# Deferring the MLP layers by one more pair and interleaving them with the one-hot selections, with gram banks spread over the second half

A Trainium2 kernel in raw Bass, reviewed for correctness before it was run.

## The reference

~~~python
import numpy as np
import jax
import jax.numpy as jnp
def _softmax(x, axis=-1):
    return jax.nn.softmax(x, axis=axis)
def _gelu(x):
    return jax.nn.gelu(x, approximate=True)
def _silu(x):
    return jax.nn.silu(x)
def _sigmoid(x):
    return jax.nn.sigmoid(x)
def _layernorm(x, axis=-1, eps=1e-05):
    m = jnp.mean(x, axis=axis, keepdims=True)
    v = jnp.var(x, axis=axis, keepdims=True)
    return (x - m) / jnp.sqrt(v + eps)
def _scatter_add(tgt, idx, src, axis=0):
    return tgt.at[idx].add(src)
def _segment_sum(src, seg, n):
    return jax.ops.segment_sum(src, seg, n)
kernel_name = 'mk_dlrm_tower_d1_rec_r8_e66ad3'
def setup_inputs(seed: int=0):
    np.random.seed(seed)
    _w = jnp.asarray
    def _rec_inputs():
        import jax
        import jax.numpy as jnp
        _tk = jax.random.key(seed)
        ids = jnp.stack([jax.random.randint(jax.random.fold_in(_tk, 200 + f), (2048,), 0, v, jnp.int32) for f, v in enumerate([12500, 1250, 1250, 1250, 1000, 1000, 1250, 12500, 12500, 125000, 12500, 1000, 1250, 1000, 12500, 12500, 1000, 1250, 1000, 12500, 1000, 1250, 1000, 1000, 12500, 1250])], axis=1)
        tbl_0 = 0.05 * jax.random.normal(jax.random.fold_in(_tk, 500 + 0), (12500, 128), jnp.float32)
        tbl_1 = 0.05 * jax.random.normal(jax.random.fold_in(_tk, 500 + 1), (1250, 128), jnp.float32)
        tbl_2 = 0.05 * jax.random.normal(jax.random.fold_in(_tk, 500 + 2), (1250, 128), jnp.float32)
        tbl_3 = 0.05 * jax.random.normal(jax.random.fold_in(_tk, 500 + 3), (1250, 128), jnp.float32)
        tbl_4 = 0.05 * jax.random.normal(jax.random.fold_in(_tk, 500 + 4), (1000, 128), jnp.float32)
        tbl_5 = 0.05 * jax.random.normal(jax.random.fold_in(_tk, 500 + 5), (1000, 128), jnp.float32)
        tbl_6 = 0.05 * jax.random.normal(jax.random.fold_in(_tk, 500 + 6), (1250, 128), jnp.float32)
        tbl_7 = 0.05 * jax.random.normal(jax.random.fold_in(_tk, 500 + 7), (12500, 128), jnp.float32)
        tbl_8 = 0.05 * jax.random.normal(jax.random.fold_in(_tk, 500 + 8), (12500, 128), jnp.float32)
        tbl_9 = 0.05 * jax.random.normal(jax.random.fold_in(_tk, 500 + 9), (125000, 128), jnp.float32)
        tbl_10 = 0.05 * jax.random.normal(jax.random.fold_in(_tk, 500 + 10), (12500, 128), jnp.float32)
        tbl_11 = 0.05 * jax.random.normal(jax.random.fold_in(_tk, 500 + 11), (1000, 128), jnp.float32)
        tbl_12 = 0.05 * jax.random.normal(jax.random.fold_in(_tk, 500 + 12), (1250, 128), jnp.float32)
        tbl_13 = 0.05 * jax.random.normal(jax.random.fold_in(_tk, 500 + 13), (1000, 128), jnp.float32)
        tbl_14 = 0.05 * jax.random.normal(jax.random.fold_in(_tk, 500 + 14), (12500, 128), jnp.float32)
        tbl_15 = 0.05 * jax.random.normal(jax.random.fold_in(_tk, 500 + 15), (12500, 128), jnp.float32)
        tbl_16 = 0.05 * jax.random.normal(jax.random.fold_in(_tk, 500 + 16), (1000, 128), jnp.float32)
        tbl_17 = 0.05 * jax.random.normal(jax.random.fold_in(_tk, 500 + 17), (1250, 128), jnp.float32)
        tbl_18 = 0.05 * jax.random.normal(jax.random.fold_in(_tk, 500 + 18), (1000, 128), jnp.float32)
        tbl_19 = 0.05 * jax.random.normal(jax.random.fold_in(_tk, 500 + 19), (12500, 128), jnp.float32)
        tbl_20 = 0.05 * jax.random.normal(jax.random.fold_in(_tk, 500 + 20), (1000, 128), jnp.float32)
        tbl_21 = 0.05 * jax.random.normal(jax.random.fold_in(_tk, 500 + 21), (1250, 128), jnp.float32)
        tbl_22 = 0.05 * jax.random.normal(jax.random.fold_in(_tk, 500 + 22), (1000, 128), jnp.float32)
        tbl_23 = 0.05 * jax.random.normal(jax.random.fold_in(_tk, 500 + 23), (1000, 128), jnp.float32)
        tbl_24 = 0.05 * jax.random.normal(jax.random.fold_in(_tk, 500 + 24), (12500, 128), jnp.float32)
        tbl_25 = 0.05 * jax.random.normal(jax.random.fold_in(_tk, 500 + 25), (1250, 128), jnp.float32)
        _rk = jax.random.fold_in(_tk, 7)
        r_dense_features = -0.000520686 + 1.00062 * jax.random.normal(jax.random.fold_in(_rk, 101), (2048, 128), jnp.float32)
        W_top1 = 0.0405887 * jax.random.normal(jax.random.fold_in(_tk, 801), (607, 512), jnp.float32)
        W_top2 = 0.0441942 * jax.random.normal(jax.random.fold_in(_tk, 802), (512, 256), jnp.float32)
        W_top3 = 0.0625 * jax.random.normal(jax.random.fold_in(_tk, 803), (256, 1), jnp.float32)
        b_top1 = jnp.zeros((512,), jnp.float32)
        b_top2 = jnp.zeros((256,), jnp.float32)
        return (r_dense_features, ids, tbl_0, tbl_1, tbl_2, tbl_3, tbl_4, tbl_5, tbl_6, tbl_7, tbl_8, tbl_9, tbl_10, tbl_11, tbl_12, tbl_13, tbl_14, tbl_15, tbl_16, tbl_17, tbl_18, tbl_19, tbl_20, tbl_21, tbl_22, tbl_23, tbl_24, tbl_25, W_top1, b_top1, W_top2, b_top2, W_top3)
    r_dense_features, ids, tbl_0, tbl_1, tbl_2, tbl_3, tbl_4, tbl_5, tbl_6, tbl_7, tbl_8, tbl_9, tbl_10, tbl_11, tbl_12, tbl_13, tbl_14, tbl_15, tbl_16, tbl_17, tbl_18, tbl_19, tbl_20, tbl_21, tbl_22, tbl_23, tbl_24, tbl_25, W_top1, b_top1, W_top2, b_top2, W_top3 = _rec_inputs()
    def _L0_rec_setup():
        import jax, jax.numpy as jnp
        import numpy as np
        F = 26
        B, D = (2048, 128)
        _IU0, _IU1 = np.triu_indices(F + 1, k=1)
        _IU0 = jnp.asarray(_IU0)
        _IU1 = jnp.asarray(_IU1)
        key = jax.random.key(seed)
        k1, k2 = jax.random.split(key)
        dense_features = jax.random.normal(k1, (B, D), dtype=jnp.float32)
        sparse_features = jax.random.normal(k2, (B, F, D), dtype=jnp.float32)
        return {'dense_features': dense_features, 'sparse_features': sparse_features}
    _L0_rec_all = _L0_rec_setup()
    _L0_rec_in = {k: v for k, v in _L0_rec_all.items() if k in ()}
    del _L0_rec_all
    return {'r_dense_features': r_dense_features, 'ids': ids, 'tbl_0': tbl_0, 'tbl_1': tbl_1, 'tbl_2': tbl_2, 'tbl_3': tbl_3, 'tbl_4': tbl_4, 'tbl_5': tbl_5, 'tbl_6': tbl_6, 'tbl_7': tbl_7, 'tbl_8': tbl_8, 'tbl_9': tbl_9, 'tbl_10': tbl_10, 'tbl_11': tbl_11, 'tbl_12': tbl_12, 'tbl_13': tbl_13, 'tbl_14': tbl_14, 'tbl_15': tbl_15, 'tbl_16': tbl_16, 'tbl_17': tbl_17, 'tbl_18': tbl_18, 'tbl_19': tbl_19, 'tbl_20': tbl_20, 'tbl_21': tbl_21, 'tbl_22': tbl_22, 'tbl_23': tbl_23, 'tbl_24': tbl_24, 'tbl_25': tbl_25, 'W_top1': W_top1, 'b_top1': b_top1, 'W_top2': W_top2, 'b_top2': b_top2, 'W_top3': W_top3}
def reference(r_dense_features, ids, tbl_0, tbl_1, tbl_2, tbl_3, tbl_4, tbl_5, tbl_6, tbl_7, tbl_8, tbl_9, tbl_10, tbl_11, tbl_12, tbl_13, tbl_14, tbl_15, tbl_16, tbl_17, tbl_18, tbl_19, tbl_20, tbl_21, tbl_22, tbl_23, tbl_24, tbl_25, W_top1, b_top1, W_top2, b_top2, W_top3):
    import jax
    import jax.numpy as jnp
    def _L0_rec_ref(dense_features, sparse_features):
        import jax, jax.numpy as jnp
        import numpy as np
        F = 26
        B, D = (2048, 128)
        _IU0, _IU1 = np.triu_indices(F + 1, k=1)
        _IU0 = jnp.asarray(_IU0)
        _IU1 = jnp.asarray(_IU1)
        combined = jnp.concatenate([dense_features[:, None, :], sparse_features], axis=1)
        interactions = jnp.einsum('bfd,bgd->bfg', combined, combined)
        interactions_flat = interactions[:, _IU0, _IU1]
        return jnp.concatenate([dense_features, interactions_flat], axis=1)
    e = jnp.stack([tbl_0[ids[:, 0]], tbl_1[ids[:, 1]], tbl_2[ids[:, 2]], tbl_3[ids[:, 3]], tbl_4[ids[:, 4]], tbl_5[ids[:, 5]], tbl_6[ids[:, 6]], tbl_7[ids[:, 7]], tbl_8[ids[:, 8]], tbl_9[ids[:, 9]], tbl_10[ids[:, 10]], tbl_11[ids[:, 11]], tbl_12[ids[:, 12]], tbl_13[ids[:, 13]], tbl_14[ids[:, 14]], tbl_15[ids[:, 15]], tbl_16[ids[:, 16]], tbl_17[ids[:, 17]], tbl_18[ids[:, 18]], tbl_19[ids[:, 19]], tbl_20[ids[:, 20]], tbl_21[ids[:, 21]], tbl_22[ids[:, 22]], tbl_23[ids[:, 23]], tbl_24[ids[:, 24]], tbl_25[ids[:, 25]]], axis=1)
    z = _L0_rec_ref(r_dense_features, e)
    z = z.reshape(z.shape[0], -1)
    h = jnp.concatenate([z, r_dense_features], axis=1)
    h = jnp.maximum(h @ W_top1 + b_top1, 0.0)
    h = jnp.maximum(h @ W_top2 + b_top2, 0.0)
    y = h @ W_top3
    return y
_drawn_inputs = setup_inputs
def setup_inputs(seed=0):
    import zlib
    import numpy as np
    out = dict(_drawn_inputs(seed))
    spreads = {'b_top1': (0.0, 0.1), 'b_top2': (0.0, 0.1)}
    factors = {}
    for name, (base, spread) in spreads.items():
        noise = np.random.default_rng([zlib.crc32(name.encode()), seed]).standard_normal(out[name].shape)
        drawn = base * np.exp(spread * noise) if base else spread * noise
        out[name] = jnp.asarray(drawn.astype(out[name].dtype))
    for name, factor in factors.items():
        out[name] = (out[name] * factor).astype(out[name].dtype)
    return out
~~~

## The kernel before

This version passed the check below.

~~~python
from contextlib import ExitStack
import concourse.bass as bass
from concourse import mybir
F32 = mybir.dt.float32
I32 = mybir.dt.int32
U32 = mybir.dt.uint32
F32R = mybir.dt.float32r
ALU = mybir.AluOpType
ACT = mybir.ActivationFunctionType
B, D, F = 2048, 128, 26
C = F + 1
T = 128
PAIR = 2 * T
NP = B // PAIR
N1, N2 = 512, 256
QUAD = 4
GS = T // 4
COLS = 2
EACH = 4 // COLS
WIDE = 128 // COLS
BLK = EACH * C
BLKC = EACH * F
GB = 8
NG = GS // GB
NH = NG // 2
RISE = WIDE * (COLS - 1) + BLK
HALF = C // 2
RPC = 9
KP = RPC * HALF
NCH = C * HALF // KP
M1, M2 = N1 // 128, N2 // 128
SEL = 9
VS = 1000
VC = -(-VS // 128)
VP = VS // VC
SPRAY = VP // 16 * 16
RAW = 6
ORDER = list(range(RAW, SEL)) + list(range(RAW))
RING = 3
EARLY = 2
FIRST = 3
PARTS = (0, 2, 5, SEL)
NGATHER = F - SEL
QUADS = [range(k, min(k + QUAD, NGATHER)) for k in range(0, NGATHER, QUAD)]
NQ = len(QUADS)
HIGH = -(1 << 12)
def feature_order(sizes):
    last = [n for n in range(F) if sizes[n] == VS][-SEL:]
    return [n for n in range(F) if n not in last] + last
def pair_rows():
    rows = [C * p + k for p in range(C - 1) for k in range(HALF)]
    return rows + list(range(HALF, 2 * HALF))
def selections(q, first, second):
    if first:
        starts = [0] + [FIRST + p * (SEL - FIRST) // (NQ - 1) for p in range(NQ)]
        return range(starts[q], starts[q + 1])
    n, early = NQ, EARLY if second else 1
    if not second:
        q, n = q - 1, n - 1
        if q < 0:
            return range(0)
    return range(early + q * (SEL - early) // n, early + (q + 1) * (SEL - early) // n)
def program(nc, x_t, ids, ids_t, tables, w_dense, w_pairs, b1, w2, b2, w3, out):
    ctx = ExitStack()
    with ctx:
        def sb(name, shape, dt=F32):
            return ctx.enter_context(nc.sbuf_tensor(name, shape, dt))
        def ps(name):
            return ctx.enter_context(nc.psum_tensor(name, [128, 512], F32))
        def sem(name):
            return ctx.enter_context(nc.semaphore(name))
        square = nc.dram_tensor("square", (C * F, PAIR), F32, kind="Internal").ap()
        ident = sb("ident", [128, 128])
        index = sb("index", [T, 2 * NP * F], I32)
        rows = [sb(f"rows{a}", [T, NGATHER, D]) for a in range(2)]
        feats = [sb(f"feats{a}", [D, GS, 4, C]) for a in range(2)]
        both_prods = sb("prods", [128, 2 * BLKC * GS])
        prods = [both_prods[:, a * BLKC * GS:(a + 1) * BLKC * GS].rearrange("p (c g) -> p c g", c=BLKC)
                 for a in range(2)]
        pairs_h2 = sb("pairs_h2", [128, (NCH + M2) * PAIR])
        pairs = pairs_h2[0:KP, 0:NCH * PAIR].rearrange("p (c s) -> p c s", c=NCH)
        h2 = pairs_h2[:, NCH * PAIR:].rearrange("p (m s) -> p m s", m=M2)
        weights = sb("weights", [128, (NCH + 1) * N1 + M1 * N2])
        wpairs = weights[0:KP, 0:NCH * N1].rearrange("p (c n) -> p c n", c=NCH)
        wdense = weights[:, NCH * N1:(NCH + 1) * N1]
        w2s = weights[:, (NCH + 1) * N1:].rearrange("p (k n) -> p k n", k=M1)
        ids_all = [sb(f"ids_all{b}", [128, SEL, PAIR], I32) for b in range(2)]
        row_of = sb("row_of", [128, VC], I32)
        onehot = [sb(f"onehot{k}", [128, VC, PAIR], F32R) for k in range(RING)]
        high = [sb(f"high{k}", [128, VC, D], F32R) for k in range(SEL)]
        low = [sb(f"low{k}", [128, VC, D], F32R) for k in range(SEL)]
        dense = sb("dense", [D, B])
        h1 = sb("h1", [128, M1, PAIR])
        masked = h1.rearrange("p m s -> p (m s)").rearrange("p (c d) -> p c d", c=VC)
        wagain = pairs_h2[:, NCH * PAIR:]
        w3s = sb("w3s", [128, M2])
        b1s = sb("b1s", [128, M1])
        b2s = sb("b2s", [128, M2])
        y = sb("y", [T, B // T])
        spare = sb("spare", [128, VC * D])
        homes = [both_prods[:, k * VC * D:(k + 1) * VC * D] for k in range(3)]
        homes += [pairs_h2[:, 0:VC * D], weights[:, 0:VC * D], weights[:, VC * D:2 * VC * D],
                  weights[:, 2 * VC * D:], dense[:, B - VC * D:], spare[:, :]]
        piece = [homes[ORDER.index(k)].rearrange("p (c d) -> p c d", c=VC) for k in range(SEL)]
        p_turn = [ps(f"p_turn{k}") for k in range(2)]
        p_pair = ctx.enter_context(nc.psum_tensor("p_gram", [128, 2, 512], F32))
        p_gram = [p_pair[:, k, :] for k in range(2)]
        p_sel = [ps(f"p_sel{k}") for k in range(2)]
        p_mlp = ps("p_mlp")
        p_rows = ps("p_rows")
        def bank1(m, tail):
            return (p_turn + p_sel)[m] if tail else p_mlp
        def bank2(m, tail):
            return p_gram[m] if tail else p_mlp
        s_zero = sem("s_zero")
        s_ident = sem("s_ident")
        s_row_of = sem("s_row_of")
        s_rows_kept = sem("s_rows_kept")
        s_first_dense = sem("s_first_dense")
        s_dense = sem("s_dense")
        s_weights = sem("s_weights")
        s_late = sem("s_late")
        s_wdense = sem("s_wdense")
        s_table = [sem(f"s_table{k}") for k in range(SEL)]
        s_masked = sem("s_masked")
        s_high = sem("s_high")
        s_low = sem("s_low")
        s_index = sem("s_index")
        s_rows = [[sem(f"s_rows{a}_{q}") for q in range(NQ)] for a in range(2)]
        s_turned = sem("s_turned")
        s_feats = sem("s_feats")
        s_fdense = sem("s_fdense")
        s_ids_all = [sem(f"s_ids_all{b}") for b in range(2)]
        s_first_ids = [sem(f"s_first_ids{n}") for n in range(len(PARTS) - 2)] + [s_ids_all[0]]
        s_onehot = sem("s_onehot")
        s_sel = sem("s_sel")
        s_fsel = sem("s_fsel")
        s_gram = sem("s_gram")
        s_prods = sem("s_prods")
        s_stored = [sem(f"s_stored{a}") for a in range(2)]
        s_pairs = sem("s_pairs")
        s_last = [sem(f"s_last{c}") for c in range(NCH)]
        s_h1 = sem("s_h1")
        s_h1r = sem("s_h1r")
        s_h2 = sem("s_h2")
        s_h2r = sem("s_h2r")
        s_y = sem("s_y")
        s_yr = sem("s_yr")
        s_out = sem("s_out")
        s_passed = sem("s_passed")
        def store_quarter(queue, a, js):
            for j in js:
                dst = square.rearrange("(f g) s -> f g s", g=F)
                lo = a * T + j * GS
                at, part = WIDE * (j // EACH) + C * (j % EACH), F * (j % EACH)
                queue.dma_start(dst[:, :, lo:lo + GS], prods[a][at:at + C, part:part + F, :]).then_inc(s_stored[a], 16)
        def load_chunks(queue, tiles, chunks):
            at, n = tiles[0] * T, len(tiles) * T
            for c in chunks:
                done = s_last[min(c, NCH - 1)] if tiles == (1,) else s_pairs
                k = min(RPC, C - 1 - c * RPC)
                if c < NCH:
                    src = bass.AP(square.tensor, C * RPC * c * PAIR + at,
                                  [[C * PAIR, k], [PAIR, HALF], [1, n]])
                    queue.dma_start(pairs[0:k * HALF, c, at:at + n], src).then_inc(done, 16)
                else:
                    src = bass.AP(square.tensor, HALF * PAIR + at, [[PAIR, HALF], [1, n]])
                    queue.dma_start(pairs[KP - HALF:KP, NCH - 1, at:at + n], src).then_inc(done, 16)
        block = ctx.enter_context(nc.Block())
        @block.sync
        def _(sp):
            def load_ids_all(i, b):
                src = ids_t[bass.ds(i, 1), :].to_broadcast([128, SEL * PAIR])
                sp.dma_start(ids_all[b].rearrange("p k s -> p (k s)"), src).then_inc(s_ids_all[b], 16)
            def load_first_ids(n):
                ks = slice(PARTS[n], PARTS[n + 1])
                src = ids_t[0:1, ks.start * PAIR:ks.stop * PAIR].to_broadcast([128, (ks.stop - ks.start) * PAIR])
                sp.dma_start(ids_all[0][:, ks, :].rearrange("p k s -> p (k s)"), src)\
                  .then_inc(s_first_ids[n], 16)
            def load_weights():
                sp.wait_ge(s_low, ORDER.index(2) + 1)
                sp.sem_inc(s_passed, 1)
                sp.dma_start(wdense[:, :], w_dense[0, :, :]).then_inc(s_weights, 16)
                sp.dma_start(wagain, w_dense[1, :, :]).then_inc(s_weights, 16)
                sp.dma_start(wpairs[:, :, :], w_pairs.rearrange("c p n -> p c n")).then_inc(s_weights, 16)
                sp.dma_start(w3s[:, :], w3).then_inc(s_weights, 16)
                sp.dma_start(b1s[:, :], b1).then_inc(s_weights, 16)
                sp.dma_start(b2s[:, :], b2).then_inc(s_weights, 16)
            def load_late():
                sp.wait_ge(s_low, SEL)
                sp.sem_inc(s_passed, 1)
                sp.dma_start(w2s[:, :, :], w2.rearrange("(k p) n -> p k n", p=128)).then_inc(s_late, 16)
                sp.dma_start(dense[:, B - VC * D:], x_t[:, B - VC * D:]).then_inc(s_late, 16)
            sp.dma_start(index[:, :], ids).then_inc(s_index, 16)
            load_first_ids(0)
            for k in range(SEL):
                t = tables[F - 1 - k].rearrange("(p c) d -> p c d", c=VC)
                raw = piece[k]
                for p in (slice(0, SPRAY), slice(SPRAY, VP)):
                    sp.dma_start(raw[p, :, :], t[p, :, :]).then_inc(s_table[k], 16)
                if k < 2:
                    load_first_ids(k + 1)
                if k == 1:
                    sp.dma_start(dense[:, 0:PAIR], x_t[:, 0:PAIR]).then_inc(s_first_dense, 16)
            load_ids_all(1, 1)
            sp.dma_start(dense[:, PAIR:B - VC * D], x_t[:, PAIR:B - VC * D]).then_inc(s_dense, 16)
            def store(i, a, first=False, js=range(4)):
                sp.wait_ge(s_prods, (2 * i + a + 1) * NG)
                sp.sem_inc(s_passed, 1)
                if a == 0 and not first:
                    sp.wait_ge(s_pairs, 64 * i)
                store_quarter(sp, a, js)
            def read_back(i, tiles, first=False, chunks=range(NCH + 1)):
                for a in tiles:
                    sp.wait_ge(s_stored[a], 64 * i + 64)
                    sp.sem_inc(s_passed, 1)
                if not first:
                    sp.wait_ge(s_h1, M1 * i)
                load_chunks(sp, tiles, chunks)
            def pair(i, b, first=False, second=False, last=False, late=False):
                if not first:
                    store(i - 1, 1, first=second)
                    read_back(i - 1, (0, 1), first=second)
                if second:
                    load_late()
                store(i, 0, first=first)
                if not (last or late):
                    sp.wait_ge(s_onehot, SEL * (i + 1))
                    sp.sem_inc(s_passed, 1)
                    load_ids_all(i + 2, b)
                if first:
                    load_weights()
                if last:
                    read_back(i, (0,))
            pair(0, 0, first=True)
            pair(1, 1, second=True)
            with sp.Fori(1, NP // 2 - 1) as h:
                for b in range(2):
                    pair(2 * h + b, b)
            pair(NP - 2, 0, late=True)
            pair(NP - 1, 1, last=True)
            store(NP - 1, 1, js=(0, 1))
            read_back(NP - 1, (1,), chunks=(0, 1))
            sp.wait_ge(s_yr, NP + 1)
            sp.dma_start(out, y[:, :]).then_inc(s_out, 16)
            sp.wait_ge(s_out, 16)
        @block.gpsimd
        def _(pool):
            def pair(i, first=False):
                for a in range(2):
                    for q, quad in enumerate(QUADS):
                        if not first:
                            pool.wait_ge(s_turned, NQ * (2 * i - 2 + a) + q + 1)
                            pool.sem_inc(s_passed, 1)
                        for f in quad:
                            pool.indirect_dma_start(
                                out=rows[a][:, f, :], out_offset=None, in_=tables[f],
                                in_offset=bass.IndirectOffsetOnAxis(
                                    ap=index[:, (2 * i + a) * F + f:(2 * i + a) * F + f + 1].bitcast(U32), axis=0),
                            ).then_inc(s_rows[a][q], 16)
            pool.iota(row_of[:, :], pattern=[[1, VC]], base=0, channel_multiplier=VC).then_inc(s_row_of, 1)
            pool.wait_ge(s_zero, 1)
            pool.affine_select(out=ident[:, :], in_=ident[:, :], compare_op=ALU.not_equal, fill=1.0,
                               base=0, pattern=[[-1, 128]], channel_multiplier=1).then_inc(s_ident, 1)
            pool.wait_ge(s_index, 16)
            pair(0, first=True)
            for i in range(1, NP):
                pair(i)
        @block.tensor
        def _(pe):
            def turn(i, a, q, first=False):
                n = NQ * (2 * i + a) + q
                quad = QUADS[q]
                pe.wait_ge(s_rows[a][q], 16 * len(quad) * (i + 1))
                if not (first and a == 0 and q < 2):
                    pe.wait_ge(s_feats, n - 1)
                for k, f in enumerate(quad):
                    mm = pe.transpose(p_turn[(NQ * a + q) % 2][:, k * T:k * T + T], rows[a][:, f, :],
                                      ident[:, :])
                mm.then_inc(s_turned, 1)
            def select_raw(k):
                pe.wait_ge(s_table[k], 32)
                pe.wait_ge(s_onehot, k + 1)
                if k >= 2:
                    pe.wait_ge(s_fsel, k - 1)
                for c in range(VC):
                    mm = pe.matmul(p_sel[k % 2][:, 0:PAIR], piece[k][0:VP, c, :],
                                   onehot[k % RING][0:VP, c, :].bitcast(F32),
                                   start=(c == 0), stop=(c == VC - 1))
                mm.then_inc(s_sel, 1)
            def select(i, k, first=False, second=False):
                n = SEL * i + k
                if first and k < RAW:
                    select_raw(k)
                    return
                pe.wait_ge(s_onehot, n + 1)
                if first or second:
                    pe.wait_ge(s_high, ORDER.index(k) + 1)
                    pe.wait_ge(s_low, ORDER.index(k) + 1)
                if not (first and k < 2):
                    pe.wait_ge(s_fsel, n - 1 if SEL % 2 == 0 or k > 0 else n)
                for c in range(VC):
                    hot = onehot[k % RING][0:VP, c, :]
                    for part in (high, low):
                        mm = pe.matmul(p_sel[k % 2][:, 0:PAIR], part[k][0:VP, c, :], hot,
                                       start=(c == 0 and part is high),
                                       stop=(c == VC - 1 and part is low))
                mm.then_inc(s_sel, 1)
            def gram(i, a, banks):
                t = 2 * i + a
                if 0 in banks:
                    pe.wait_ge(s_feats, NQ * (t + 1))
                    pe.wait_ge(s_fsel, SEL * (i + 1))
                    pe.wait_ge(s_fdense, t + 1)
                for b in banks:
                    n = NG * t + b
                    if not (isinstance(n, int) and n < 2):
                        pe.wait_ge(s_prods, n - 1)
                    for k in range(GB):
                        for tile in range(COLS):
                            js = slice(EACH * tile, EACH * tile + EACH)
                            group = feats[a][:, GB * b + k, js, :].rearrange("d j f -> d (j f)")
                            mm = pe.matmul(p_gram[b % 2][WIDE * tile:WIDE * tile + BLK, BLKC * k:BLKC * k + BLKC], group,
                                           feats[a][:, GB * b + k, js, 1:C], start=True, stop=True)
                    mm.then_inc(s_gram, 1)
            def layer1(i, m, first=False):
                if m >= 1:
                    pe.wait_ge(s_h1r, M1 * i + m)
                elif not first:
                    pe.wait_ge(s_yr, i)
                cols = slice(128 * m, 128 * m + 128)
                pe.matmul(bank1(m, False)[:, 0:PAIR], wdense[:, cols], dense[:, bass.ds(i * PAIR, PAIR)],
                          start=True, stop=False)
                if m == 0:
                    pe.wait_ge(s_pairs, 64 * (i + 1))
                for c in range(NCH):
                    mm = pe.matmul(bank1(m, False)[:, 0:PAIR], wpairs[:, c, cols], pairs[:, c, :],
                                   start=False, stop=(c == NCH - 1))
                mm.then_inc(s_h1, 1)
            def layer1_dense(tile):
                for m in range(M1):
                    pe.matmul(bank1(m, True)[:, 0:T], wdense[:, 128 * m:128 * m + 128],
                              dense[:, tile * T:tile * T + T], start=True, stop=False)
            def layer1_pairs(own, last=False):
                for c in range(NCH):
                    if last:
                        pe.wait_ge(s_last[c], 32 if c == NCH - 1 else 16)
                    elif c == 0:
                        pe.wait_ge(s_pairs, 64 * NP)
                    for m in range(M1):
                        mm = pe.matmul(bank1(m, True)[:, 0:T], wpairs[:, c, 128 * m:128 * m + 128],
                                       pairs[:, c, own], start=False, stop=(c == NCH - 1))
                        if c == NCH - 1:
                            mm.then_inc(s_h1, 1)
            def layer2(u, own, blocks=range(M2), tail=False):
                if not tail:
                    pe.wait_ge(s_h1r, M1 * (u + 1))
                for m in blocks:
                    if not tail and m >= 1:
                        pe.wait_ge(s_h2r, M2 * u + m)
                    for k in range(M1):
                        if tail and m == 0:
                            pe.wait_ge(s_h1r, M1 * u + k + 1)
                        mm = pe.matmul(bank2(m, tail)[:, 0:own.stop - own.start],
                                       w2s[:, k, 128 * m:128 * m + 128], h1[:, k, own],
                                       start=(k == 0), stop=(k == M1 - 1))
                    mm.then_inc(s_h2, 1)
            def layer3(u, own):
                for a in range(own.start // T, own.stop // T):
                    for k in range(M2):
                        if a == own.start // T and (k == 0 or own.stop - own.start == T):
                            pe.wait_ge(s_h2r, M2 * u + (k + 1 if own.stop - own.start == T else M2))
                        mm = pe.matmul(p_mlp[:, a:a + 1], h2[:, k, a * T:a * T + T], w3s[:, k:k + 1],
                                       start=(k == 0), stop=(k == M2 - 1))
                mm.then_inc(s_y, 1)
            both = slice(0, PAIR)
            def pair(i, first=False, second=False, last=False):
                if second:
                    gram(0, 1, range(NG))
                for q in range(NQ):
                    if first:
                        for k in selections(q, first, second):
                            select(i, k, first, second)
                    turn(i, 0, q, first)
                    if q < 2 and not (first or second):
                        gram(i - 1, 1, range(NH * q, NH * q + (NH + 1) // 2))
                        if q == 0:
                            select(i, 0)
                        gram(i - 1, 1, range(NH * q + (NH + 1) // 2, NH * q + NH))
                    for k in selections(q, first, second) if not first else ():
                        select(i, k, first, second)
                if second:
                    pe.wait_ge(s_weights, 96)
                    pe.wait_ge(s_wdense, 1)
                    pe.wait_ge(s_dense, 16)
                for q in range(NQ):
                    turn(i, 1, q, first)
                    if q < 2:
                        for m in range(2 * q, 2 * q + 2):
                            if not first:
                                layer1(i - 1, m, first=second)
                            gram(i, 0, range(NH * m // 2, NH * (m + 1) // 2))
                    if first and q < EARLY:
                        select(1, q, second=True)
                    if q == 2 and second:
                        pe.wait_ge(s_late, 32)
                    if q in (2, 3) and not first:
                        layer2(i - 1, both, (q - 2,))
                    if q == NQ - 1 and not (first or last):
                        layer3(i - 1, both)
            pe.wait_ge(s_ident, 1)
            pair(0, first=True)
            pair(1, second=True)
            with pe.Fori(2, NP - 1) as i:
                pair(i)
            pair(NP - 1, last=True)
            gram(NP - 1, 1, range(NG))
            layer1_dense(2 * (NP - 1))
            layer3(NP - 2, both)
            layer1_pairs(slice(0, T))
            pe.wait_ge(s_prods, 2 * NP * NG)
            layer2(NP - 1, slice(0, T), tail=True)
            layer1_dense(2 * NP - 1)
            pe.wait_ge(s_yr, NP - 1)
            layer3(NP - 1, slice(0, T))
            layer1_pairs(slice(T, PAIR), last=True)
            layer2(NP, slice(T, PAIR), tail=True)
            pe.wait_ge(s_yr, NP)
            layer3(NP, slice(T, PAIR))
        @block.scalar
        def _(act):
            def keep(i, a, q, first=False):
                quad = QUADS[q]
                act.wait_ge(s_turned, NQ * (2 * i + a) + q + 1)
                dst = feats[a][:, :, :, 1 + quad[0]:1 + quad[-1] + 1].rearrange("d g j f -> d f j g")
                src = p_turn[(NQ * a + q) % 2][:, 0:len(quad) * T].rearrange("d (f j g) -> d f j g", j=4, g=GS)
                nc.scalar.activation(dst, src, ACT.Copy).then_inc(s_feats, 1)
            def high_bits(k):
                act.wait_ge(s_masked, ORDER.index(k) + 1)
                nc.scalar.activation(high[k][0:VP, :, :], masked[0:VP, :, :], ACT.Copy).then_inc(s_high, 1)
            def keep_dense(i, a):
                src = dense[:, bass.ds((2 * i + a) * T, T)].rearrange("d (j g) -> d j g", j=4)
                nc.scalar.activation(feats[a][:, :, :, 0].rearrange("d g j -> d j g"), src,
                                     ACT.Copy).then_inc(s_fdense, 1)
            def keep_selected(i, k, first=False):
                f = C - 1 - k
                if k == 0 and not first:
                    act.wait_ge(s_gram, NG * 2 * i)
                act.wait_ge(s_sel, SEL * i + k + 1)
                for a in range(2):
                    src = p_sel[k % 2][:, a * T:a * T + T].rearrange("d (j g) -> d j g", j=4)
                    ins = nc.scalar.activation(feats[a][:, :, :, f].rearrange("d g j -> d j g"), src, ACT.Copy)
                ins.then_inc(s_fsel, 1)
            def keep_prods(i, a, banks, first=False):
                t = 2 * i + a
                if first:
                    act.wait_ge(s_low, 3)
                if banks[0] == 0 and not first:
                    act.wait_ge(s_stored[a], 64 * i)
                for b in banks:
                    act.wait_ge(s_gram, NG * t + b + 1)
                    src = p_gram[b % 2][0:RISE, 0:GB * BLKC].rearrange("p (g c) -> p c g", g=GB)
                    nc.scalar.activation(prods[a][0:RISE, :, GB * b:GB * b + GB], src, ACT.Copy)\
                      .then_inc(s_prods, 1)
            def pair(i, first=False, second=False):
                if not first:
                    act.wait_ge(s_gram, NG * (2 * i - 1))
                keep_dense(i, 0)
                if second:
                    keep_prods(0, 1, range(NG), first=True)
                    high_bits(4)
                for q in range(NQ):
                    if first:
                        for k in selections(q, first, second):
                            if RAW <= k + 2 < SEL:
                                high_bits(k + 2)
                            keep_selected(i, k, first)
                    keep(i, 0, q, first)
                    if not (first or second) and q < 2:
                        keep_prods(i - 1, 1, range(NH * q, NH * q + NH))
                    if second and q == 0:
                        for k in range(EARLY):
                            keep_selected(i, k)
                        high_bits(5)
                    if q == 1 and not (first or second):
                        keep_selected(i, 0)
                    for k in selections(q, first, second) if not first else ():
                        keep_selected(i, k, first)
                keep_dense(i, 1)
                for q in range(NQ):
                    if first and q != 3:
                        high_bits(min(q, 3))
                    keep(i, 1, q, first)
                    if q < 2:
                        keep_prods(i, 0, range(NH * q, NH * q + NH), first=first)
            act.wait_ge(s_first_dense, 16)
            pair(0, first=True)
            act.wait_ge(s_dense, 16)
            pair(1, second=True)
            act.wait_ge(s_late, 32)
            with act.Fori(2, NP) as i:
                pair(i)
            keep_prods(NP - 1, 1, range(NG))
            act.wait_ge(s_prods, 2 * NP * NG)
            store_quarter(act, 1, (2, 3))
            act.wait_ge(s_stored[1], 64 * NP)
            load_chunks(act, (1,), (2, 3))
        @block.vector
        def _(dve):
            def split_high(k):
                dve.wait_ge(s_table[k], 32)
                if k != ORDER[0]:
                    dve.wait_ge(s_low, ORDER.index(k))
                raw = piece[k]
                nc.vector.tensor_scalar(masked[0:VP, :, :].bitcast(I32), raw[0:VP, :, :].bitcast(I32),
                                        HIGH, None, ALU.bitwise_and).then_inc(s_masked, 1)
            def split_low(k):
                dve.wait_ge(s_masked, ORDER.index(k) + 1)
                dve.wait_ge(s_high, ORDER.index(k) + 1)
                if k < RAW:
                    dve.wait_ge(s_sel, k + 1)
                raw = piece[k]
                nc.vector.tensor_tensor(low[k][0:VP, :, :], raw[0:VP, :, :], masked[0:VP, :, :],
                                        ALU.subtract).then_inc(s_low, 1)
            def make_onehot(i, b, k, first=False):
                if first and k in PARTS:
                    dve.wait_ge(s_first_ids[PARTS.index(k)], 16)
                elif k == 0:
                    dve.wait_ge(s_ids_all[b], 16 * (i // 2 + 1) if isinstance(i, int) else 8 * (i - b) + 16)
                if k >= RING:
                    dve.wait_ge(s_sel, SEL * i + k - RING + 1)
                elif k == 0 and not first:
                    dve.wait_ge(s_sel, SEL * i)
                at = ids_all[b][:, k, :]
                at = bass.AP(at.tensor, at.offset, [list(at.ap[0]), [0, VC], [1, PAIR]])
                of = p_rows[:, 0:VC].bitcast(I32)
                of = bass.AP(of.tensor, of.offset, [list(of.ap[0]), [1, VC], [0, PAIR]])
                nc.vector.tensor_tensor(onehot[k % RING][:, :, :], at, of, ALU.is_equal).then_inc(s_onehot, 1)
            def relu1(u, own, m, tail=False):
                dve.wait_ge(s_h1, M1 * u + m + 1)
                nc.vector.tensor_scalar(h1[:, m, own], bank1(m, tail)[:, 0:own.stop - own.start],
                                        b1s[:, m:m + 1], 0.0, ALU.add, ALU.max).then_inc(s_h1r, 1)
            def relu2(u, own, m, tail=False):
                dve.wait_ge(s_h2, M2 * u + m + 1)
                nc.vector.tensor_scalar(h2[:, m, own], bank2(m, tail)[:, 0:own.stop - own.start],
                                        b2s[:, m:m + 1], 0.0, ALU.add, ALU.max).then_inc(s_h2r, 1)
            def result(u, tile, own):
                own = slice(own.start // T, own.stop // T)
                dve.wait_ge(s_y, u + 1)
                nc.vector.tensor_copy(y[:, bass.ds(tile, own.stop - own.start)], p_mlp[:, own])\
                         .then_inc(s_yr, 1)
            nc.vector.memset(ident[:, :], 0.0).then_inc(s_zero, 1)
            nc.vector.memset(p_pair[32:64, :, :], 0.0)
            dve.wait_ge(s_row_of, 1)
            nc.vector.tensor_copy(p_rows[:, 0:VC].bitcast(I32), row_of[:, :]).then_inc(s_rows_kept, 1)
            dve.wait_ge(s_rows_kept, 1)
            for k in range(RAW):
                make_onehot(0, 0, k, first=True)
            for k in range(RAW, SEL):
                split_high(k)
                make_onehot(0, 0, k, first=True)
                split_low(k)
            def pair(i, b, second=False, last=False):
                own = slice(0, PAIR)
                for k in range(RING, SEL):
                    if second and k < RAW:
                        split_high(k)
                    make_onehot(i, b, k)
                    if second and k < RAW:
                        split_low(k)
                if second:
                    dve.wait_ge(s_weights, 96)
                    nc.vector.tensor_tensor(wdense[:, :], wdense[:, :], wagain, ALU.add)\
                             .then_inc(s_wdense, 1)
                for m in range(M1):
                    relu1(i - 1, own, m)
                    if m % 2 == 1 and not last:
                        make_onehot(i + 1, 1 - b, m // 2)
                for m in range(M2):
                    relu2(i - 1, own, m)
                result(i - 1, 2 * (i - 1), own)
                if not last:
                    for k in range(M1 // 2, RING):
                        make_onehot(i + 1, 1 - b, k)
            for k in range(RING):
                split_high(k)
                make_onehot(1, 1, k)
                split_low(k)
            pair(1, 1, second=True)
            with dve.Fori(1, NP // 2 - 1) as h:
                for b in range(2):
                    pair(2 * h + b, b)
            pair(NP - 2, 0)
            pair(NP - 1, 1, last=True)
            for a in range(2):
                own = slice(a * T, a * T + T)
                for m in range(M1):
                    relu1(NP - 1 + a, own, m, tail=True)
                for m in range(M2):
                    relu2(NP - 1 + a, own, m, tail=True)
                result(NP - 1 + a, 2 * (NP - 1) + a, own)
def kernel(**inputs):
    import numpy as np
    import concourse.bacc as bacc
    from concourse.bass_utils import run_bass_kernel_spmd
    w1 = np.asarray(inputs["W_top1"])
    order = feature_order([inputs[f"tbl_{n}"].shape[0] for n in range(F)])
    place = [0] + [1 + n for n in order]
    f, g = np.triu_indices(C, k=1)
    row_of = {(int(p), int(q)): D + n for n, (p, q) in enumerate(zip(f, g))}
    rows = [row_of[tuple(sorted((place[r // F], place[r % F + 1])))] for r in pair_rows()]
    ids = np.asarray(inputs["ids"])[:, order]
    arrays = {
        "in_x_t": np.ascontiguousarray(np.asarray(inputs["r_dense_features"]).T),
        "in_ids": np.ascontiguousarray(ids.reshape(2 * NP, T, F).transpose(1, 0, 2).reshape(T, 2 * NP * F)),
        "in_ids_t": np.ascontiguousarray(ids.T[:F - 1 - SEL:-1].reshape(SEL, NP, PAIR).transpose(1, 0, 2)
                                         .reshape(NP, SEL * PAIR)),
        "in_w_dense": np.ascontiguousarray(np.stack([w1[0:D], w1[D + len(f):]])),
        "in_w_pairs": np.ascontiguousarray(w1[rows].reshape(NCH, KP, N1)),
        "in_b1": np.ascontiguousarray(np.asarray(inputs["b_top1"]).reshape(M1, 128).T),
        "in_w2": np.ascontiguousarray(inputs["W_top2"]),
        "in_b2": np.ascontiguousarray(np.asarray(inputs["b_top2"]).reshape(M2, 128).T),
        "in_w3": np.ascontiguousarray(np.asarray(inputs["W_top3"]).reshape(M2, 128).T),
    }
    for n in range(F):
        arrays[f"in_table_{n}"] = np.ascontiguousarray(inputs[f"tbl_{order[n]}"])
    nc = bacc.Bacc("TRN2", target_bir_lowering=False, num_devices=1)
    ap = {k: nc.dram_tensor(k, a.shape, mybir.dt.from_np(a.dtype), kind="ExternalInput").ap()
          for k, a in arrays.items()}
    out = nc.dram_tensor("out_y", (T, B // T), F32, kind="ExternalOutput").ap()
    program(nc, ap["in_x_t"], ap["in_ids"], ap["in_ids_t"], [ap[f"in_table_{n}"] for n in range(F)],
            ap["in_w_dense"], ap["in_w_pairs"], ap["in_b1"], ap["in_w2"], ap["in_b2"], ap["in_w3"],
            out)
    r = run_bass_kernel_spmd(nc, [arrays], core_ids=[0])
    return np.ascontiguousarray(r.results[0]["out_y"].T).reshape(B, 1)
~~~

## The change

The change runs layers 1 to 3 for pair i-2, rather than i-1, inside pair i. The layer 1 blocks sit between the one-hot selections of the first half, so the tensor engine has other work while the vector engine applies bias and ReLU. The gram banks of the first tile go out one per quad of transposes, and the scalar engine evacuates them in the same rhythm. The one-hot ring waits only for the selection that last used its slot, and pair 2 and the last pair get their own handling to fill and drain the deeper pipeline.

~~~diff
--- before.py
+++ after.py
@@ -373,9 +373,9 @@
                         mm = pe.matmul(p_mlp[:, a:a + 1], h2[:, k, a * T:a * T + T], w3s[:, k:k + 1],
                                        start=(k == 0), stop=(k == M2 - 1))
                 mm.then_inc(s_y, 1)
             both = slice(0, PAIR)
-            def pair(i, first=False, second=False, last=False):
+            def pair(i, first=False, second=False, third=False, last=False):
                 if second:
                     gram(0, 1, range(NG))
                 for q in range(NQ):
                     if first:
@@ -386,33 +386,42 @@
                         gram(i - 1, 1, range(NH * q, NH * q + (NH + 1) // 2))
                         if q == 0:
                             select(i, 0)
                         gram(i - 1, 1, range(NH * q + (NH + 1) // 2, NH * q + NH))
+                    if q == 4 and not (first or second):
+                        layer1(i - 2, 3)
                     for k in selections(q, first, second) if not first else ():
                         select(i, k, first, second)
-                if second:
-                    pe.wait_ge(s_weights, 96)
-                    pe.wait_ge(s_wdense, 1)
-                    pe.wait_ge(s_dense, 16)
+                        if k in (1, 3, 5) and not second:
+                            layer1(i - 2, k // 2, first=third)
+                        if k == 7 and not second:
+                            layer2(i - 2, both, (0,))
+                if not (first or second):
+                    layer2(i - 2, both, (1,))
                 for q in range(NQ):
                     turn(i, 1, q, first)
-                    if q < 2:
-                        for m in range(2 * q, 2 * q + 2):
-                            if not first:
-                                layer1(i - 1, m, first=second)
-                            gram(i, 0, range(NH * m // 2, NH * (m + 1) // 2))
+                    if last and q in (1, 2, 3):
+                        layer1(i - 1, q - 1)
+                    if q < NG:
+                        gram(i, 0, (q,))
                     if first and q < EARLY:
                         select(1, q, second=True)
-                    if q == 2 and second:
-                        pe.wait_ge(s_late, 32)
-                    if q in (2, 3) and not first:
-                        layer2(i - 1, both, (q - 2,))
-                    if q == NQ - 1 and not (first or last):
-                        layer3(i - 1, both)
+                    if q == 0 and not (first or second):
+                        layer3(i - 2, both)
+                    if last and q == 3:
+                        layer1(i - 1, 3)
+                        layer2(i - 1, both, (0,))
+                if last:
+                    layer2(i - 1, both, (1,))
             pe.wait_ge(s_ident, 1)
             pair(0, first=True)
             pair(1, second=True)
-            with pe.Fori(2, NP - 1) as i:
+            pe.wait_ge(s_weights, 96)
+            pe.wait_ge(s_wdense, 1)
+            pe.wait_ge(s_dense, 16)
+            pe.wait_ge(s_late, 32)
+            pair(2, third=True)
+            with pe.Fori(3, NP - 1) as i:
                 pair(i)
             pair(NP - 1, last=True)
             gram(NP - 1, 1, range(NG))
             layer1_dense(2 * (NP - 1))
@@ -490,10 +499,10 @@
                 for q in range(NQ):
                     if first and q != 3:
                         high_bits(min(q, 3))
                     keep(i, 1, q, first)
-                    if q < 2:
-                        keep_prods(i, 0, range(NH * q, NH * q + NH), first=first)
+                    if q < NG:
+                        keep_prods(i, 0, (q,), first=first)
             act.wait_ge(s_first_dense, 16)
             pair(0, first=True)
             act.wait_ge(s_dense, 16)
             pair(1, second=True)
@@ -526,12 +535,10 @@
                 if first and k in PARTS:
                     dve.wait_ge(s_first_ids[PARTS.index(k)], 16)
                 elif k == 0:
                     dve.wait_ge(s_ids_all[b], 16 * (i // 2 + 1) if isinstance(i, int) else 8 * (i - b) + 16)
-                if k >= RING:
+                if k >= RING or not first:
                     dve.wait_ge(s_sel, SEL * i + k - RING + 1)
-                elif k == 0 and not first:
-                    dve.wait_ge(s_sel, SEL * i)
                 at = ids_all[b][:, k, :]
                 at = bass.AP(at.tensor, at.offset, [list(at.ap[0]), [0, VC], [1, PAIR]])
                 of = p_rows[:, 0:VC].bitcast(I32)
                 of = bass.AP(of.tensor, of.offset, [list(of.ap[0]), [1, VC], [0, PAIR]])
@@ -559,40 +566,48 @@
             for k in range(RAW, SEL):
                 split_high(k)
                 make_onehot(0, 0, k, first=True)
                 split_low(k)
-            def pair(i, b, second=False, last=False):
-                own = slice(0, PAIR)
+            def second_pair(i, b):
                 for k in range(RING, SEL):
-                    if second and k < RAW:
+                    if k < RAW:
                         split_high(k)
                     make_onehot(i, b, k)
-                    if second and k < RAW:
+                    if k < RAW:
                         split_low(k)
-                if second:
-                    dve.wait_ge(s_weights, 96)
-                    nc.vector.tensor_tensor(wdense[:, :], wdense[:, :], wagain, ALU.add)\
-                             .then_inc(s_wdense, 1)
-                for m in range(M1):
-                    relu1(i - 1, own, m)
-                    if m % 2 == 1 and not last:
-                        make_onehot(i + 1, 1 - b, m // 2)
-                for m in range(M2):
-                    relu2(i - 1, own, m)
-                result(i - 1, 2 * (i - 1), own)
-                if not last:
-                    for k in range(M1 // 2, RING):
-                        make_onehot(i + 1, 1 - b, k)
+                dve.wait_ge(s_weights, 96)
+                nc.vector.tensor_tensor(wdense[:, :], wdense[:, :], wagain, ALU.add)\
+                         .then_inc(s_wdense, 1)
+                for k in range(RING):
+                    make_onehot(i + 1, 1 - b, k)
+            def pair(i, b, last=False):
+                own = slice(0, PAIR)
+                for k in range(RING, SEL + RING):
+                    if k < SEL:
+                        make_onehot(i, b, k)
+                    elif not last:
+                        make_onehot(i + 1, 1 - b, k - SEL)
+                    if k in (4, 6, 8, 9):
+                        relu1(i - 2, own, (4, 6, 8, 9).index(k))
+                    if k >= 10:
+                        relu2(i - 2, own, k - 10)
+                result(i - 2, 2 * (i - 2), own)
             for k in range(RING):
                 split_high(k)
                 make_onehot(1, 1, k)
                 split_low(k)
-            pair(1, 1, second=True)
+            second_pair(1, 1)
             with dve.Fori(1, NP // 2 - 1) as h:
                 for b in range(2):
                     pair(2 * h + b, b)
             pair(NP - 2, 0)
             pair(NP - 1, 1, last=True)
+            own = slice(0, PAIR)
+            for m in range(M1):
+                relu1(NP - 2, own, m)
+            for m in range(M2):
+                relu2(NP - 2, own, m)
+            result(NP - 2, 2 * (NP - 2), own)
             for a in range(2):
                 own = slice(a * T, a * T + T)
                 for m in range(M1):
                     relu1(NP - 1 + a, own, m, tail=True)
~~~

## The check

The check is the build for the chip, then a run in the instruction-level simulator with its race detector on. The run must end, and the outputs must be finite and agree with the reference within bounds. The ways it can end:

A. it passes
B. a data race: two accesses to the same memory (SBUF, PSUM or DRAM) that nothing orders, a PSUM bank conflict among them
C. a semaphore race: a wait that different increments can meet, or an increment or clear that is not ordered with a wait and can change what the wait sees
D. deadlock or hang: instructions wait on each other for ever, whether the build finds the cycle, the simulator stops, or the run times out
E. NaN or inf turns up in an output or on the way
F. wrong values: finite, but they differ from the reference by more than the check allows
G. a read of memory that was never written or still holds another tile's data, or an access out of bounds
H. the build refuses the kernel: no space, an operand or instruction that the hardware rules do not allow, or a check of the builder such as low-precision accumulation
I. the chip stops the program with an error

## The review, before the run

Constants: NP=8, NQ=5, NG=4, M1=4, M2=2, SEL=9, RING=3.

**PE against DVE order (deadlock).** This is the riskiest place.
- For a normal pair, `selections` gives k=1,2 / 3,4 / 5,6 / 7,8 for q=1..4.
- PE order is sel0, sel1, L1(0), sel2, sel3, L1(1), sel4, sel5, L1(2), sel6, L1(3), sel7, L2(0), sel8, L2(1), then L3 after `turn(i,1,0)` and gram bank 0.
- DVE order is hot3, hot4, relu1(0), hot5, hot6, relu1(1), hot7, hot8, relu1(2), next hot0, relu1(3), next hot1, relu2(0), next hot2, relu2(1), result.
- L1(1) needs relu1(0), behind hot4, which needs sel1. L1(2) needs hot6, hence sel3. L1(3) needs hot8, hence sel5.
- L2(0) needs next hot0, hence sel6. L2(1) needs next hot1, hence sel7. L3 needs next hot2, hence sel8. Each is earlier on PE, so there is no cycle.
- Next hot0 also needs the ids of i+1. Sync loads them at the end of its pair i-1, which depends on nothing in PE pair i.

**One-hot ring.** `if k >= RING or not first` waits for `SEL * i + k - RING + 1`. At k=0 that is 9i-2, so select(i-1,6) has finished. Slot 0 was last used by k=6, and 9 is a multiple of 3. Slots 1 and 2 follow likewise. Raw-table reuse has its own `s_sel, k + 1` wait in `split_low`.

**`pairs` and `square`.**
- `read_back(i-1)` waits for `s_h1` 4(i-1), so layer1(i-2) has finished. That now happens in PE pair i, q=4.
- layer1(i-2) waits for `s_pairs` 64(i-1), filled in sync pair i-1. Of the layer 1 work, that load needed only layer1(i-3).
- `store(i,0)` still waits for `s_pairs` 64i before overwriting `square`.

**`p_mlp`.** Each block waits for the previous DVE read: `s_h1r` M1·u+m, then M1(u+1), `s_h2r` 2u+1 and 2u+2, then `s_yr` u+1. Only u=0 omits the `s_yr` wait, through `first=third`.

**`h1`, `h2`.** relu1(u+1) follows `s_h1` from layer1(u+1), which PE issues after layer2(u). relu2 and layer3 are ordered the same way. `h1` doubles as `masked`, and `h2` as `wagain`. PE waits for `s_wdense` before pair 2, which places relu1(0) and relu2(0) after the last split and the add.

**Gram and ACT.** PE runs turn q, gram q; ACT runs keep q, keep_prods q. gram(i,0,b) waits for `s_prods` n-1, so the bank used two earlier is drained. The feature waits are at bank 0 and cover later banks by PE order. ACT's pair-start wait for NG(2i-1) still covers the end of gram(i-1,0).

**Fill.** Before pair 2, PE waits for `s_weights` 96 (six DMAs), `s_dense` and `s_late` 32. `load_late` is in sync pair 1 and needs `s_low` 9, which `second_pair` provides without PE pair 2. ids for pair 2 reach `s_ids_all[0]` = 32.

**Drain.**
- PE pairs 2..7 run u=0..5, and pair 7 also runs layers 1 and 2 of u=6 in its second half. layer1(6,0) needs `s_yr` 6 (layer3(5) is at q=0) and `s_pairs` 448 (needs `s_h1` 24).
- DVE issues relu1, relu2 and result for u=6 after its last pair. layer3(6) waits for `s_h2r` 14.
- Tail units 7 and 8 start at `s_h1` 28. Results total 9, matching `s_yr` NP+1.
- ACT's final `load_chunks` has no `s_h1` wait. Its `s_prods` 64 implies gram(7,1) finished, and layer1(6) precedes that on PE, so overwriting `pairs` is ordered.

**Rest.** SBUF and PSUM allocations, shapes and arithmetic are unchanged. Offsets such as `(i-2)*PAIR` start at 0 and stay in range. Each accumulation group closes before another opens in its bank.

Least trusted: the last pair's second half, where layer1(6) is threaded between transposes and grams while sync finishes `read_back(6)`. The counts above close it.

Chances: A 88%, B 4%, C 1%, D 4%, E 0.5%, F 1%, G 0.5%, H 1%, I 0%.

Forecast: A.

## The result

The version passed the check.

## An earlier try

An earlier version of this change deadlocked:

~~~text
DeadlockException: Deadlock detected!
simulate(): machine quiescent with 24 timeline(s) still parked — deadlock:
  core 0 I-165: parked on SemWait { wait: SyncWait { sync_type: semaphore, id: 143, ant_name: Some("s_prods"), wait_mode: sem_ge_reg, wait_value: None, wait_reg: Some("SP_tmp_162") }, receive_overhead_ns: 0 }
  core 0 I-2155: parked on DeviceAcquire { device: Engine { engine: PE, component: WAIT_STAGE }, role: OTHER, parts: DeviceParts { mask: 65535, mode: 0 } }
  core 0 I-2155: parked on SemWait { wait: SyncWait { sync_type: semaphore, id: 151, ant_name: Some("s_h1r"), wait_mode: sem_ge_imm, wait_value: Some(4), wait_reg: None }, receive_overhead_ns: 29 }
  core 0 I-2156: parked on DeviceAcquire { device: Engine { engine: PE, component: WAIT_STAGE }, role: OTHER, parts: DeviceParts { mask: 65535, mode: 0 } }
  core 0 I-2157: parked on DeviceAcquire { device: Engine { engine: PE, component: WAIT_STAGE }, role: OTHER, parts: DeviceParts { mask: 65535, mode: 0 } }
  core 0 I-2158: parked on DeviceAcquire { device: Engine { engine: PE, component: WAIT_STAGE }, role: OTHER, parts: DeviceParts { mask: 65535, mode: 0 } }
[cut]
~~~

From that version to this one:

~~~diff
--- before.py
+++ after.py
@@ -536,10 +536,8 @@
                     dve.wait_ge(s_first_ids[PARTS.index(k)], 16)
                 elif k == 0:
                     dve.wait_ge(s_ids_all[b], 16 * (i // 2 + 1) if isinstance(i, int) else 8 * (i - b) + 16)
-                if k >= RING:
+                if k >= RING or not first:
                     dve.wait_ge(s_sel, SEL * i + k - RING + 1)
-                elif k == 0 and not first:
-                    dve.wait_ge(s_sel, SEL * i)
                 at = ids_all[b][:, k, :]
                 at = bass.AP(at.tensor, at.offset, [list(at.ap[0]), [0, VC], [1, PAIR]])
                 of = p_rows[:, 0:VC].bitcast(I32)
~~~

## Which parts matter

Each of these was run through the same check:

- the change without its part at lines 390 to 410 (from `for k in selections(q, first, second) if not first else ():`) of the kernel before: deadlocked ("DeadlockException: Deadlock detected! / simulate(): machine quiescent with 48 timeline(s) still parked — deadlock: /   core 0 I-113: parked on SemWait { wait: SyncWait { sync_type: semaphore, id: 143, ant_name: Some("s_prods"), wait_mode: sem_ge_imm, wait_value: Some(12), wait_reg: None }, receive_overhead_ns: 0 }")
- the change without its part at lines 414 to 495 (from `with pe.Fori(2, NP - 1) as i:`) of the kernel before: passed the check

## Why

**The edge that decides it.** For a normal pair i, the tensor engine's code order near the end of the first half is:
- `select(i, 6)`
- `turn` for q=4
- `layer1(i - 2, 3)`
- `select(i, 7)`
- `layer2(i - 2, both, (0,))`
- `select(i, 8)`
- `layer2(i - 2, both, (1,))`

The vector engine's order at k=9 is the next pair's one-hot 0, then `relu1` of block 3.

`layer2` opens with `pe.wait_ge(s_h1r, M1 * (u + 1))`, so it needs `relu1` block 3. That sits behind one-hot 0 of pair i+1.

With `dve.wait_ge(s_sel, SEL * i + k - RING + 1)`, one-hot 0 of pair i+1 waits for 9(i+1)-2 = 9i+7. That count is the completion of `select(i, 6)`, which comes before `layer2` on the tensor engine, so no cycle forms through this wait.

**What the earlier try shows.** The old line `dve.wait_ge(s_sel, SEL * i)` made the same one-hot wait for 9(i+1), which includes `select(i, 8)`. On the tensor engine that selection comes after `layer2` block 0. `layer2` waited for `relu1` block 3, which sat behind one-hot 0 on the vector engine, and one-hot 0 waited for `select(i, 8)` behind `layer2`.

The log fits. It shows a wait on `s_h1r` with immediate value 4, which is `M1 * (0 + 1)`: the first `layer2` of u=0, in the unrolled pair 2. The vector engine's own entry is not among the lines shown, so that half is read from the code.

The fix is only as weak as it can safely be. Ring slot `k % RING` was last read by selection 6+k of the previous pair, because 9 is a multiple of 3, and 9i+k-2 is exactly that selection's completion. One less would let a one-hot be overwritten while it is read (not run). Moving `relu1` block 3 behind the next pair's one-hot 2 would bring the cycle back, since that one-hot needs `select(i, 8)` (not run).

**The two engines had to move together.** The run without the part from `for k in selections(q, first, second) if not first else ():` deadlocked. It restores `layer1(i - 1, m, first=second)` on the tensor engine while the vector engine still runs `relu1(i - 2, ...)`.

In pair 1 the tensor engine reaches `layer1(0, 1)`, which waits for `s_h1r` 1. The matching `relu1` is in the vector engine's pair 2, behind one-hot 3 of that pair, which waits for `s_sel` 19. That is `select(2, 0)`, which the tensor engine issues only in its pair 2.

Only gram bank 0 of tile 2 precedes the block, so `s_prods` stops at 9. A wait for 12 stays parked, as printed. The message does not name an engine. That the wait belongs to the sync engine's `store(1, 0)` is read from the count and from the tensor engine's stopping point, since its own wait for 12, in `gram(1, 1)`, comes later.

**Waits that are not what holds it.** The run without the part from `with pe.Fori(2, NP - 1) as i:` passed. It drops the four tensor-engine waits on `s_weights`, `s_wdense`, `s_dense` and `s_late`, the separate pair 2 and the `keep_prods` rhythm. Other orderings cover them:
- The vector engine waits for `s_weights` and adds into `wdense` before one-hot 0 of pair 2. `select(2, 0)` waits for that one-hot through `s_onehot` and precedes `layer1(0, 0)`.
- The scalar engine waits for `s_dense` before pair 1 and for `s_late` before pair 2. The tensor engine's `turn` waits on `s_feats` carry both on.
- Without `third`, `layer1(0, 0)` would wait for `s_yr` 0, which is always met.

**Not settled.** No run isolates the drain: `layer1(i - 1, ...)` in the last pair and the scalar engine's final `load_chunks`. The passing run covers them only together with everything else.

## On a chip

The simulator pass says nothing about whether the finer interleaving pays on a chip. The Trainium skill's TensorE page says the array clock halves after an idle window of about 3.4 µs, and nothing shown measures the gaps in this schedule.

## The review in hindsight

The forecast was right, and the deciding step was "L2(0) needs next hot0, hence sel6. L2(1) needs next hot1, hence sel7." It depends on the ring wait, 9i+7 for one-hot 0, whose condition is what separates this version from the deadlocked try.

One step was true but named a wait that the order does not depend on. "PE waits for `s_wdense` before pair 2, which places relu1(0) and relu2(0) after the last split and the add" gives the work to a wait that a passing run does without. `select(2, 0)` already carries the order to the tensor engine through `s_onehot`, and the `relu` calls wait for that engine's `s_h1` and `s_h2`.

The closing pick for least trust, the last pair's second half, has no run against it. The runs that failed both point at the tensor and vector order that the review treated first.

## What to carry to other kernels

When work of one engine is threaded between another's steps, write both engines' orders side by side and resolve every wait value to the exact instruction that meets it. A wait that is stronger than its buffer needs can be harmless in one order and close a cycle in the next. When a stage in which two engines wait on each other is deferred by a trip, defer both engines' parts in the same change. A run that passes without a wait suggests that some other chain carries the order there, so find that chain in the code before crediting the wait or dropping it.
